# A change to a kernel

A Trainium2 kernel in raw Bass. Each change is traced through the code before it is run; then its result is given, and at the end why.

## The inputs

From the reference program:

~~~python
kernel_name = 'mk_gnn_resnorm_d4_gnn_r16_0c8bf1'
~~~

The reference program's inputs, by name, type and shape:

~~~text
x: float32 [6250, 256]
src: int32 [106250]
dst: int32 [106250]
edge_weight: float32 [106250]
L0_gnn_weight: float32 [256, 256]
L0_gnn_attn_l: float32 [4, 64]
L0_gnn_attn_r: float32 [4, 64]
L1_gnn_W: float32 [256, 256]
L2_gnn_W1: float32 [256, 256]
L2_gnn_b1: float32 [256]
L2_gnn_W2: float32 [256, 256]
L2_gnn_b2: float32 [256]
L3_gnn_W: float32 [256, 256]
~~~

## The kernel

This version passes the check below. Parts that the changes do not touch are left out, as marked.

~~~python
from contextlib import ExitStack
import concourse.bass as bass
from concourse import mybir
F32 = mybir.dt.float32
BF16 = mybir.dt.bfloat16
I32 = mybir.dt.int32
U32 = mybir.dt.uint32
U16 = mybir.dt.uint16
ALU = mybir.AluOpType
ACT = mybir.ActivationFunctionType
AX = mybir.AxisListType
N, D, E = 6250, 256, 106250
P = 128
NBK = 49
LAST = N - (NBK - 1) * P
EC = 831
ETAIL = E - (P - 1) * EC
NCH = E // P + NBK + 1
KC = 896
# ... lines 20 to 26 stand in the diff
class Queues:
    def __init__(self, sems):
        self.sem = sems
        self.n = {e: 0 for e in sems}
        self.dma_n = {}
        self.seen = {e: {} for e in list(sems) + ["sync"]}
        self.code = {e: [] for e in list(sems) + ["sync"]}
    def _waits(self, eng, waits):
        out = []
        for sem, val in waits:
            if self.seen[eng].get(sem, 0) < val:
                self.seen[eng][sem] = val
                out.append((sem, val))
        return out
    def op(self, eng, fn, *waits):
        self.n[eng] += 1
        self.code[eng].append((self._waits(eng, waits), fn, self.sem[eng], 1))
        return (self.sem[eng], self.n[eng])
    def dma(self, eng, fn, sem, *waits):
        self.dma_n[sem] = self.dma_n.get(sem, 0) + 16
        self.code[eng].append((self._waits(eng, waits), fn, sem, 16))
        return (sem, self.dma_n[sem])
    def plain(self, eng, fn, *waits):
        self.code[eng].append((self._waits(eng, waits), fn, None, 0))
    def branch(self, engines, inner, flag, *waits):
        for name in engines:
            def fn(eng, name=name):
# ... lines 54 to 61 stand in the diff
            if sem is not None:
                ins.then_inc(sem, by)
def program(nc, a, out):
    dr = lambda n, s, d=F32: nc.dram_tensor(n, s, d, kind="Internal").ap()
    T0, T1, T2, T3, T4 = (dr("T0", (N, 260)), dr("T1", (N + 1, D)), dr("T2", (N + 1, D)),
# ... lines 67 to 70 left out
    BKD, BKS = dr("BKD", (1, KC), I32), dr("BKS", (1, KC), I32)
    with ExitStack() as ctx:
        sb = lambda n, s, d=F32: ctx.enter_context(nc.sbuf_tensor(n, s, d))
        sem = lambda n: ctx.enter_context(nc.semaphore(n))
        X = sb("X", [P, NBK, D])
        ACC = sb("ACC", [P, NBK, AW])
        iot = sb("iot", [P, P])
        pid = sb("pid", [P, 1])
        ident = sb("ident", [P, P])
# ... lines 80 to 83 left out
        iok = sb("iok", [P, KC], F16)
        W0 = sb("W0", [P, 2, AW])
        W1, W2, W3, W4r = (sb(f"Wt{i}", [P, 2, D]) for i in range(4))
        W4 = W0
        b1, b2 = (sb(f"bc{i}", [P, D]) for i in range(2))
        hb = [sb(f"hb{i}", [P, D]) for i in range(3)]
        atl, atr, wtmp = hb
        keyi = [sb(f"keyi{i}", [P, EC], I32) for i in range(2)]
# ... lines 92 to 96 left out
        sc = [sb(f"sc{i}", [P, KC]) for i in range(2)]
        ti, tj = (t_[:, 0:EC].bitcast(I32) for t_ in sc)
        rk = sb("rk", [P, KC])
        cnt = sb("cnt", [P, NBK])
        s49 = [sb(f"s49{i}", [P, NBK]) for i in range(5)]
        i49 = [sb(f"i49{i}", [P, NBK], I32) for i in range(2)]
        bks7, bkst = sb("bks7", [P, 7]), sb("bkst", [P, 7])
        bki = sb("bki", [P, 7], I32)
        sti = sb("sti", [P, 7], I32)
        scr = sb("scr", [P, 4 * 832])
        big = [sb(f"big{i}", [P, 8 * (P + NBK)], F16) for i in range(2)]
        wD = sb("wD", [P, KC])
        idx = sb("idx", [P, KC], U32)
        dlo = sb("dlo", [P, KC])
        row = sb("row", [1, KC], I32)
        flag = sb("flag", [1, 1], I32)
        srcN = sb("srcN", [P, NBK], I32)
# ... lines 114 to 119 stand in the diff
        M2 = [sb(f"M2{i}", [P, P]) for i in range(2)]
# ... lines 121 to 148 stand in the diff
                lambda t: op(V, lambda e: e.reciprocal(r[1], r[0]), root),
                lambda t: op(V, lambda e: e.tensor_tensor(r[2], r[1], r[1], ALU.mult), t),
                lambda t: op(V, lambda e: e.scalar_tensor_tensor(out=r[3], in0=src, scalar=-0.5, in1=r[2],
                                                                 op0=ALU.mult, op1=ALU.mult), t),
# ... lines 153 to 160 stand in the diff
        io = lambda t_, pat, cm: op(G_, lambda e: e.iota(t_, pat, base=0, channel_multiplier=cm,
                                                         allow_small_or_imprecise_dtypes=True))
# ... lines 163 to 166 left out
        c_iok = io(iok[:, :], [[1, KC]], 0)
# ... lines 168 to 187 left out
        for t_, n_, pad, z in ((LD, "dst", dlo[:, 0:PADN // P].bitcast(I32), z_p1),
                               (LS, "src", wD[:, 0:PADN // P].bitcast(I32), z_p0),
                               (LW, "edge_weight", wD[:, 0:PADN // P], z_p0)):
# ... lines 191 to 193 left out
        l_nodes = []
        for t_, n_ in ((srcN, "src"), (dstN, "dst")):
            l_nodes.append(load(t_[:, 0:48], a[n_][0:48 * P].rearrange("(b p) -> p b", p=P), slow=True))
            l_nodes.append(load(t_[0:LAST, 48:49], a[n_][48 * P:N].rearrange("(p o) -> p o", o=1), z_idx, slow=True))
        l_src = load_edges(keyi[1], a["src"], z_key[1])
        l_we = load_edges(we, a["edge_weight"], z_we)
        l_w = [load(t_[:, :, :], a[n_].rearrange("(t p) d -> p t d", p=P), eng=S)
               for t_, n_ in ((W1, "L1_gnn_W"), (W2, "L2_gnn_W1"), (W3, "L2_gnn_W2"), (W4r, "L3_gnn_W"))]
        l_b = [load(t_[:, :], a[n_].rearrange("(o d) -> o d", o=1).to_broadcast([P, D]), eng=S)
               for t_, n_ in ((b1, "L2_gnn_b1"), (b2, "L2_gnn_b2"))]
        z_rows = [load(t_[0:1, :], wD[0:1, 0:D], z_p0, eng=S) for t_ in (T1, T2, T3, T4)]
# ... lines 205 to 207 left out
        for t in range(2):
            for col, at in ((256, atr), (260, atl)):
                m_ = op(V, lambda e, t=t, at=at: e.tensor_tensor(wtmp[:, :], W0[:, t, 0:D], at[:, :], ALU.mult),
# ... lines 211 to 217 stand in the diff
            n = len(use["ph"])
            w_ph = [use["ph"][n - 2]] if n >= 2 else []
            for t in range(2):
                mt = op(T, lambda e, t=t: e.matmul(ph[:, 0:width], xt[:, t, :], Wt[:, t, 0:width],
                                                  start=t == 0, stop=t == 1), cp, *w_ph)
            use["xt"].append(mt)
            use["ph"].append(evac(ph, mt))
        def project(src_ap, Wt, width, ready, evac):
            n = len(use["pt"])
            pt, ph, xt = PT[n % 2], PH[n % 2], xT[n % 3]
            w_pt = [use["pt"][n - 2]] if n >= 2 else []
            op(T, lambda e: e.transpose(pt[:, 0:P], src_ap[:, 0:P], ident[:, :]), c_id, *ready, *w_pt)
            tr = op(T, lambda e: e.transpose(pt[:, P:2 * P], src_ap[:, P:2 * P], ident[:, :]))
# ... lines 231 to 236 stand in the diff
            return tr
        def rows_of(b):
            return LAST if b == NBK - 1 else P
        def split(key, lk, guard, op=op):
            t = op(V, lambda e: e.tensor_scalar(ti[:, :], key[:, :], 7, None, ALU.logical_shift_right), *lk, *guard)
# ... lines 242 to 248 stand in the diff
                w_ = [counts[b - 2]] if b >= 2 else []
                counts.append(op(V, lambda e, b=b: e.tensor_scalar(
# ... lines 251 to 257 left out
            v = op(V, lambda e: e.tensor_copy(s49[0][:, :], i49[1][:, :]), v)
            incl = op(V, lambda e: e.tensor_tensor_scan(s49[1][:, :], s49[0][:, :], zb[:, 0:NBK], 0.0, ALU.add, ALU.add), v, c_zb)
# ... lines 260 to 265 stand in the diff
                le, s49[1][:, :].unsqueeze(1).to_broadcast([P, 7, NBK]),
                kio[:, :].unsqueeze(2).to_broadcast([P, 7, NBK]), ALU.is_le), incl, c_kio)
# ... lines 268 to 281 left out
        def slots(res, op=op, after=[]):
# ... lines 283 to 293 left out
        def degrees(res, bank, after, lag=1):
            groups, mms = [], []
            def products(n):
                x2, ol, oh, c0, g = groups[n]
                for i in range(g):
                    c = c0 + i
                    m_ = op(T, lambda e, ol=ol, oh=oh, i=i, c=c: e.matmul(
                        bank[:, 0:NBK], ol[:, :, i], oh[:, :, i], start=c == 0, stop=c == EC - 1), x2, *after)
                mms.append(m_)
            for n, c0 in enumerate(range(0, EC, 8)):
                g = min(8, EC - c0)
                B = big[n % 2]
                ol = B[:, 0:g * P].rearrange("p (j g) -> p j g", g=g)
                oh = B[:, 8 * P:8 * P + g * NBK].rearrange("p (j g) -> p j g", g=g)
                free = [mms[n - 2]] if n >= 2 else []
                op(V, lambda e, ol=ol, c0=c0, g=g: e.tensor_tensor(
                    ol, irep[:, :, 0:g], lof[:, c0:c0 + g].unsqueeze(1).to_broadcast([P, P, g]), ALU.is_equal),
                    *free, *after, c_rep)
                x2 = op(V, lambda e, oh=oh, c0=c0, g=g: e.tensor_tensor(
                    oh, irep[:, 0:NBK, 0:g], hi[:, c0:c0 + g].unsqueeze(1).to_broadcast([P, NBK, g]), ALU.is_equal))
                groups.append((x2, ol, oh, c0, g))
                if n >= lag:
                    products(n - lag)
                yield 0.95
            for n in range(len(groups) - lag, len(groups)):
                products(n)
            res["deg"] = mms[-1]
        def finish(gen):
            for _ in gen:
                pass
# ... lines 324 to 332 left out
        for b in range(T0_FIRST):
# ... lines 334 to 340 stand in the diff
        for t_, dram, i32 in ((KD, LD, 1), (KS, LS, 1), (KW, LW, 0)):
            for t in range(7):
                s_ = dma(G_, lambda e, t_=t_, dram=dram, t=t: e.indirect_dma_start(
                    t_[:, t * P:(t + 1) * P], None, dram,
                    bass.IndirectOffsetOnAxis(ap=sti[:, t:t + 1].bitcast(U32), axis=0)), s_sl, rD["starts"], *l_pad)
        deg = degrees(rD, PA[3], hk)
# ... lines 347 to 350 left out
        t0_done = [t0_st[0], t0_st[1]]
        g0 = []
# ... lines 353 to 362 stand in the diff
        v = op(V, lambda e: e.tensor_scalar(degI[:, :], degI[:, :], 1.0, None, ALU.max), v2)
        v = rsqrt_all(d1, degI[:, :], v)
        k1 = op(V, lambda e: e.tensor_tensor(d1[:, :], d1[:, :], dk[:, :], ALU.mult), v2, v)
# ... lines 366 to 370 left out
        msk = op(V, lambda e: e.tensor_tensor(v3(rk[:, :]), v3(scf[1]), bt7, ALU.is_equal), v, *rD["free"])
# ... lines 372 to 378 left out
        fl = op(V, lambda e: e.tensor_scalar(flag[:, :], PA[0][0:1, 0:1], float(E), None, ALU.is_equal), pt_)
        l_row = []
        bkl = load(BKD.rearrange("o (p t) -> (o p) t", t=7), bki[:, :], rD["bki"])
        cps = []
        for i, (src_, dst_, tk) in enumerate(((scf[0], idx[:, :], val), (scf[1], dlo[:, :], lv), (KW, wD[:, :], wv))):
            for h, (ta, tb) in enumerate(((0, 4), (4, 7))):
                bank = PA[(2 * i + h) % 3 + 1]
                g_ = [cps[2 * i + h - 3]] if 2 * i + h >= 3 else [rD["free"][1], k1]
                for t in range(ta, tb):
                    tr = op(T, lambda e, t=t, ta=ta, bank=bank, src_=src_: e.transpose(
                        bank[:, (t - ta) * P:(t - ta + 1) * P], src_[:, t * P:(t + 1) * P], ident[:, :]), tk, *g_)
# ... lines 390 to 396 stand in the diff
            small, ready, tok = [], [], {}
            def tiny():
# ... lines 399 to 413 stand in the diff
                    h["t"] = h["parts"](h.get("t"))
                small.extend([first, lambda: None, part, part, part, part, last])
# ... lines 416 to 431 stand in the diff
                if step >= NBK:
                    tiny()
                    tiny()
# ... lines 435 to 446 stand in the diff
                return do
# ... lines 448 to 457 left out
        hfree = {}
        heads = lambda t_: t_.rearrange("p (h d) -> p h d", h=4)
# ... lines 460 to 508 stand in the diff
                    cost = next(background, None)
                    if cost is None:
                        background = None
                    else:
# ... lines 513 to 543 stand in the diff
        rF = {"base": rD["base"], "free": []}
        pay = scr[:, 0:2 * EC].rearrange("p (c o) -> p c o", o=2)
        adr = scr[:, 2 * EC:3 * EC].bitcast(I32)
        zf = o2(V, lambda e: e.memset(scr[:, 0:2 * NCH], 0.0))
        zd = load(SLOTD.rearrange("(p k) o -> p (k o)", p=P), scr[:, 0:2 * NCH], zf, queue=fb)
        finish(slots(rF, op=o2, after=hk2))
# ... lines 550 to 569 left out
        v = o2(V, lambda e: e.tensor_scalar(idxi, idxi, 7, None, ALU.logical_shift_right), v)
# ... lines 571 to 582 stand in the diff
            f = op(V, lambda e: e.tensor_scalar(sc[0][:, 0:EC], keyi[0][:, :], 1.0, 128.0, ALU.add, ALU.mult), rS["slots"])
            f = op(V, lambda e: e.tensor_tensor(A_, sc[0][:, 0:EC], lof[:, :], ALU.add), f)
            f = op(V, lambda e: e.tensor_copy(ti, A_), f)
            yield 2.0
            f = op(V, lambda e: e.tensor_scalar(tj, ti, 1023, None, ALU.bitwise_and), f)
            f = op(V, lambda e: e.tensor_copy(B_, tj), f)
            f = op(V, lambda e: e.tensor_scalar(tj, ti, 10, None, ALU.logical_shift_right), f)
            f = op(V, lambda e: e.tensor_copy(A_, tj), f)
            yield 2.5
            f = op(V, lambda e: e.tensor_copy(ti, rk[:, 0:EC]), f)
            f = op(V, lambda e: e.tensor_scalar(tj, ti, 127, None, ALU.bitwise_and), f)
            f = op(V, lambda e: e.tensor_copy(L_, tj), f)
            yield 2.5
# ... lines 596 to 620 stand in the diff
            rS["n"] = op(V, lambda e: e.tensor_scalar(npv, pv, -1.0, None, ALU.mult), rS["pay"], rS.get("p0", rS["pay"]))
            L_, K_ = (scr[:, i * 832:i * 832 + EC] for i in (2, 3))
            oh = [big[i][:, 0:NCH] for i in range(2)]
# ... lines 624 to 634 stand in the diff
                rd.append(op(V, lambda e, c=c: e.tensor_scalar(oh[c % 2], iok[:, 0:NCH], K_[:, c:c + 1], None,
                                                               ALU.is_equal), *free))
                v = op(S, lambda e, c=c: e.activation(ab[c % 2][:, :], iot[:, :], ACT.Abs, bias=L_[:, c:c + 1], scale=-1.0),
                       *(w0 if c < 2 else [rl[c - 2]]))
                rl.append(op(S, lambda e, c=c: e.activation(ol[c % 2], ab[c % 2][:, :], ACT.Relu, bias=pv[:, c:c + 1],
                                                            scale=npv[:, c:c + 1]), v, *free))
                if c >= 1:
# ... lines 642 to 700 stand in the diff
        block.vector(lambda e: q.run("vector", e))
# ... lines 702 to 718 left out
~~~

## The check

Each version is built for the chip and then run in the instruction-level simulator with its race detector on. The run must end, and the outputs must be finite and agree with the reference within bounds. A version can fail by a data race, a semaphore race, a deadlock, NaN or inf, wrong values, a read of memory that it has not written, or a refusal by the build. The simulator fills memory that was never written with NaN and refuses most reads of bytes that still belong to an earlier tile.

## Change 1, to the kernel above

~~~diff
--- before.py
+++ after.py
@@ -20,7 +20,10 @@
 PADN = (KC - E // P + 1) * P
 AW = 264
 EPS = 1e-5
-NG, NM, NA = 7, 4, 4
+NG, NM = 7, 4
+NCF, PER_BLOCK, SLACK = 860, 17.5, 2.5
+GROUPS = [0, 7, 14, 21, 28, 35, 42, 46, 49]
+GROUP_OF = [sum(b >= g for g in GROUPS[1:]) for b in range(NBK)]
 UNSLOTTED = float(127 + 128 * 1000)
 F16 = mybir.dt.float16
 T0_FIRST = 20
@@ -54,8 +57,55 @@
                 with eng.If(eng.value_load(flag, min_val=0, max_val=1) < 1):
                     inner.run(name, eng)
             self.plain(name, fn, *waits)
+    def either(self, flag, versions, keep, *waits):
+        before = (dict(self.n), dict(self.dma_n), {e: dict(v) for e, v in self.seen.items()})
+        copy_ = lambda d: {k: list(v) if isinstance(v, list) else v for k, v in d.items()}
+        kept = [copy_(d) for d in keep]
+        whole, made = self.code, []
+        for version in versions:
+            self.n, self.dma_n = dict(before[0]), dict(before[1])
+            self.seen = {e: dict(v) for e, v in before[2].items()}
+            for d, k_ in zip(keep, kept):
+                d.clear()
+                d.update(copy_(k_))
+            self.code = {e: [] for e in whole}
+            version()
+            made.append((self.n, self.dma_n, self.seen, self.code))
+        (n0, m0, e0, _), (n1, m1, e1, _) = made
+        self.n = {e: max(n0[e], n1[e]) for e in n0}
+        for n_, _, _, code in made:
+            for e in n_:
+                rest = self.n[e] - n_[e]
+                if rest:
+                    at = max(i for i, c in enumerate(code[e]) if c[2] is self.sem[e])
+                    w_, fn, sem_, by = code[e][at]
+                    code[e][at] = (w_, fn, sem_, by + rest)
+        self.dma_n = {**m0, **m1}
+        assert all(m0[s_] == m1[s_] for s_ in m0 if s_ in m1)
+        self.seen = {e: {s_: min(v, e1[e].get(s_, 0)) for s_, v in e0[e].items()} for e in e0}
+        last = {self.sem[e]: self.n[e] for e in self.n}
+        def settle(x):
+            if isinstance(x, list):
+                return [settle(y) for y in x]
+            if isinstance(x, tuple) and len(x) == 2 and x[0] in last and x[1] > before[0][by_sem[x[0]]]:
+                return (x[0], last[x[0]])
+            return x
+        by_sem = {self.sem[e]: e for e in self.n}
+        for d in keep:
+            for k_ in d:
+                d[k_] = settle(d[k_])
+        self.code = whole
+        for name in whole:
+            def fn(eng, name=name):
+                with eng.If(eng.value_load(flag, min_val=0, max_val=1) < 1):
+                    self.play(made[0][3][name], eng)
+                with eng.Else():
+                    self.play(made[1][3][name], eng)
+            self.plain(name, fn, *waits)
     def run(self, name, eng):
-        for waits, fn, sem, by in self.code[name]:
+        self.play(self.code[name], eng)
+    def play(self, code, eng):
+        for waits, fn, sem, by in code:
             for s, v in waits:
                 eng.wait_ge(s, v)
             ins = fn(eng)
@@ -114,6 +164,8 @@
         dstN = sb("dstN", [P, NBK], I32)
         degI, degS = sb("degI", [P, NBK]), sb("degS", [P, NBK])
         d1, d2, d3, dk = (sb(f"d{i}", [P, NBK]) for i in range(4))
+        vpe = sb("vpe", [P, NBK])
+        late_, okD, okS = sb("late", [P, 1]), sb("okD", [1, 1], I32), sb("okS", [1, 1], I32)
         G = [sb(f"G{i}", [P, D + 1]) for i in range(NG)]
         M = [sb(f"M{i}", [P, P]) for i in range(NM)]
         xT = [sb(f"xT{i}", [P, 2, P]) for i in range(3)]
@@ -121,28 +173,32 @@
         st = sb("st", [P, NBK, 6])
         mv = sb("mv", [P, NBK, 2])
         rstd, nmr = sb("rstd", [P, NBK]), sb("nmr", [P, NBK])
-        rq = [sb(f"rq{i}", [P, NBK]) for i in range(4)]
+        rq, rqs = ([sb(f"{n_}{i}", [P, NBK]) for i in range(4)] for n_ in ("rq", "rqs"))
         al = sb("al", [P, NBK, 4])
         alb = sb("alb", [P, NBK, 4])
         amx = sb("amx", [P, NBK])
         tot = sb("tot", [P, 1])
-        PA = [ctx.enter_context(nc.psum_tensor(f"PA{i}", [P, 512], F32)) for i in range(NA)]
+        PA = [ctx.enter_context(nc.psum_tensor(f"PA{i}", [P, 512], F32)) for i in range(4)]
         PT = [ctx.enter_context(nc.psum_tensor(f"PT{i}", [P, 512], F32)) for i in range(2)]
         PH = [ctx.enter_context(nc.psum_tensor(f"PH{i}", [P, 512], F32)) for i in range(2)]
         q = Queues({e: sem(f"s_{e}") for e in ("vector", "scalar", "tensor", "gpsimd")})
         fb = Queues({e: sem(f"f_{e}") for e in ("vector", "scalar", "tensor", "gpsimd")})
         op, dma = q.op, q.dma
         V, S, T, G_ = "vector", "scalar", "tensor", "gpsimd"
-        s_g = [sem(f"s_g{i}") for i in range(NG)]
         s_st = [sem(f"s_st{i}") for i in range(2)]
         s_sD, s_out, s_sl = sem("s_sD"), sem("s_out"), sem("s_sl")
-        s_l0 = [sem(f"s_l0{i}") for i in range(7)]
+        s_l0 = [sem(f"s_l0{i}") for i in range(len(GROUPS) - 1)]
         ndma = [0]
+        sems_ = {}
+        def by_name(n_):
+            if n_ not in sems_:
+                sems_[n_] = sem(n_)
+            return sems_[n_]
         def load(dst, src, *waits, eng="sync", slow=False, queue=None):
             ndma[0] += 1
             return (queue or q).dma(eng, lambda e: e.dma_start(dst, src, allow_slow_non_contiguous=slow),
-                                    sem(f"s_ld{ndma[0]}"), *waits)
-        def rsqrt(dst, src, sl, tok):
+                                    by_name(f"s_ld{ndma[0]}"), *waits)
+        def rsqrt(dst, src, sl, tok, rq=rq):
             r = [t_[:, sl] for t_ in rq]
             root = op(S, lambda e: e.activation(r[0], src, ACT.Sqrt), tok)
             parts = [
@@ -153,8 +209,8 @@
                 lambda t: op(V, lambda e: e.scalar_tensor_tensor(out=dst[:, sl], in0=r[3], scalar=1.5, in1=r[1],
                                                                  op0=ALU.add, op1=ALU.mult), t)]
             return lambda t: parts.pop(0)(t)
-        def rsqrt_all(dst, src, tok):
-            part, t = rsqrt(dst, src, slice(0, NBK), tok), None
+        def rsqrt_all(dst, src, tok, rq=rq):
+            part, t = rsqrt(dst, src, slice(0, NBK), tok, rq), None
             for _ in range(4):
                 t = part(t)
             return t
@@ -211,7 +267,7 @@
                         l_w0, *l_at, *wa)
                 wa = [op(V, lambda e, t=t, col=col: e.tensor_reduce(
                     W0[:, t, col:col + 4], wtmp[:, :].rearrange("p (h d) -> p h d", h=4), AX.X, ALU.add), m_)]
-        use = {"pt": [], "ph": [], "xt": []}
+        use = {"pt": [], "ph": [], "xt": [], "tr": []}
         held = []
         def multiply():
             xt, ph, Wt, width, cp, evac = held.pop(0)
@@ -231,6 +287,7 @@
             w_xt = [use["xt"][n - 3]] if n >= 3 else []
             cp = op(S, lambda e: e.copy(xt[:, :, :].rearrange("p t n -> p (t n)"), pt[:, 0:2 * P]), tr, *w_xt)
             use["pt"].append(cp)
+            use["tr"].append(tr)
             if held:
                 multiply()
             held.append((xt, ph, Wt, width, cp, evac))
@@ -242,7 +299,7 @@
             t1 = op(V, lambda e: e.tensor_copy(hi[:, :], ti[:, :]), t)
             t2 = op(V, lambda e: e.tensor_scalar(tj[:, :], key[:, :], 127, None, ALU.bitwise_and))
             return [t1, op(V, lambda e: e.tensor_copy(lof[:, :], tj[:, :]), t2)]
-        def chunk_map(res, banks, key_tok, guard, op=op, starts=False):
+        def chunk_map(res, banks, key_tok, guard, ok, op=op, starts=False):
             b0, b1_ = banks
             counts = []
             for b in range(NBK):
@@ -260,6 +317,10 @@
             v = op(V, lambda e: e.tensor_tensor(s49[2][:, :], s49[1][:, :], s49[0][:, :], ALU.subtract), incl)
             v = op(V, lambda e: e.tensor_scalar(s49[3][:, :], s49[2][:, :], 128.0, -1.0, ALU.mult, ALU.add), v)
             res["base"] = op(V, lambda e: e.tensor_tensor(s49[4][:, :], b0[:, 0:NBK], s49[3][:, :], ALU.add), v, p1)
+            u = op(V, lambda e: e.scalar_tensor_tensor(out=cnt[:, :], in0=iot[:, 0:NBK], scalar=-PER_BLOCK, in1=s49[1][:, :],
+                                                       op0=ALU.mult, op1=ALU.add), incl, p1, p2)
+            u = op(V, lambda e: e.tensor_reduce(late_[:, :], cnt[:, :], AX.X, ALU.max), u)
+            res["ok"] = op(V, lambda e: e.tensor_scalar(ok[:, :], late_[0:1, :], PER_BLOCK + SLACK, None, ALU.is_le), u)
             yield 2.0
             le = rk[:, 0:7 * NBK].rearrange("p (t b) -> p t b", t=7)
             u = op(V, lambda e: e.tensor_tensor(
@@ -334,7 +395,7 @@
             t0_block(b)
         hk = split(keyi[0], l_dst, [])
         rD = {}
-        finish(chunk_map(rD, (PA[0], PA[1]), hk, [], starts=True))
+        finish(chunk_map(rD, (PA[0], PA[1]), hk, [], okD, starts=True))
         KD, KS = (scr[:, i * KC:(i + 1) * KC].bitcast(I32) for i in range(2))
         KW = scr[:, 2 * KC:3 * KC]
         sl = []
@@ -353,10 +414,10 @@
         for b in range(NBK):
             dma(G_, lambda e, b=b: e.indirect_dma_start(
                 ACC[:, b, 0:260], None, T0, bass.IndirectOffsetOnAxis(ap=dstN[:, b:b + 1].bitcast(U32), axis=0)),
-                s_l0[b // 7], *t0_done, *l_nodes)
+                s_l0[GROUP_OF[b]], *t0_done, *l_nodes)
             g0.append(dma(G_, lambda e, b=b: e.indirect_dma_start(
                 al[:, b, :], None, TL, bass.IndirectOffsetOnAxis(ap=srcN[:, b:b + 1].bitcast(U32), axis=0)),
-                s_l0[b // 7], *t0_done, *l_nodes))
+                s_l0[GROUP_OF[b]], *t0_done, *l_nodes))
         finish(deg)
         v = op(V, lambda e: e.tensor_copy(degI[:, :], PA[3][:, 0:NBK]), rD["deg"])
         v2 = op(V, lambda e: e.tensor_scalar(dk[:, :], degI[:, :], 0.0, None, ALU.is_gt), v)
@@ -390,7 +451,7 @@
                 dv = dst_.rearrange("p (k t) -> p t k", t=7)[:, ta:tb, :]
                 cps.append(op(V, lambda e, dv=dv, bank=bank, ta=ta, tb=tb: e.tensor_copy(
                     dv, bank[:, 0:(tb - ta) * P].rearrange("p (t k) -> p t k", k=P)), tr, *l_pad, *z_rows))
-        def transition(stages, then, more=[], before=None):
+        def transition(stages, then, before=None):
             stages = stages + [
                 lambda b, tok: op(V, lambda e: e.bn_stats(st[:, b, :], X[:, b, :]), tok),
                 lambda b, tok: op(V, lambda e: e.bn_aggr(mv[:, b, :], st[:, b, :]), tok)]
@@ -399,15 +460,15 @@
                 if small:
                     small.pop(0)()
             def normalize(g, stt):
-                s7 = slice(7 * g, 7 * g + 7)
+                sg = slice(GROUPS[g], GROUPS[g + 1])
                 h = {}
                 def first():
-                    t = op(V, lambda e: e.tensor_scalar(dk[:, s7], mv[:, s7, 1], EPS, None, ALU.add), stt, *more)
-                    h["parts"] = rsqrt(rstd, dk[:, s7], s7, t)
+                    t = op(V, lambda e: e.tensor_scalar(vpe[:, sg], mv[:, sg, 1], EPS, None, ALU.add), stt)
+                    h["parts"] = rsqrt(rstd, vpe[:, sg], sg, t)
                 def last():
-                    t = op(V, lambda e: e.scalar_tensor_tensor(out=nmr[:, s7], in0=mv[:, s7, 0], scalar=-1.0,
-                                                               in1=rstd[:, s7], op0=ALU.mult, op1=ALU.mult), h["t"])
-                    for b in range(7 * g, 7 * g + 7):
+                    t = op(V, lambda e: e.scalar_tensor_tensor(out=nmr[:, sg], in0=mv[:, sg, 0], scalar=-1.0,
+                                                               in1=rstd[:, sg], op0=ALU.mult, op1=ALU.mult), h["t"])
+                    for b in range(GROUPS[g], GROUPS[g + 1]):
                         ready.append((b, op(S, lambda e, b=b: e.activation(
                             X[:, b, :], X[:, b, :], ACT.Identity, bias=nmr[:, b:b + 1], scale=rstd[:, b:b + 1]), t)))
                 def part():
@@ -416,16 +477,20 @@
             done_ = 0
             step = 0
             while done_ < NBK:
-                if before is not None and step % 7 == 0 and step < NBK:
-                    small.extend(before(step // 7 + 1))
+                if before is not None:
+                    for g in range(len(GROUPS) - 1):
+                        if step == before[1](g):
+                            small.extend(before[0](g))
                 for j in reversed(range(len(stages))):
                     b = step - j
                     if 0 <= b < NBK:
+                        yield min(step, NBK - 1)
                         tok[b] = stages[j](b, tok.get(b))
                         tiny()
-                        if j == len(stages) - 1 and b % 7 == 6:
-                            normalize(b // 7, tok[b])
+                        if j == len(stages) - 1 and b + 1 in GROUPS:
+                            normalize(GROUP_OF[b], tok[b])
                 if ready:
+                    yield min(step, NBK - 1)
                     then(*ready.pop(0))
                     done_ += 1
                 tiny()
@@ -435,12 +500,11 @@
                 step += 1
         soft = {}
         def softmax(g):
-            if g >= 7:
-                return []
-            s7 = slice(7 * g, 7 * g + 7)
+            s7 = slice(GROUPS[g], GROUPS[g + 1])
+            n7 = GROUPS[g + 1] - GROUPS[g]
             A_, B_ = al[:, s7, :], alb[:, s7, :]
-            bc = lambda t_: t_[:, s7].unsqueeze(2).to_broadcast([P, 7, 4])
-            h = {"t": g0[7 * g + 6]}
+            bc = lambda t_: t_[:, s7].unsqueeze(2).to_broadcast([P, n7, 4])
+            h = {"t": g0[GROUPS[g + 1] - 1]}
             def nxt(eng, fn):
                 def do():
                     h["t"] = soft[g] = op(eng, fn, h["t"])
@@ -460,49 +524,64 @@
         mix = [
             lambda b, tok: op(V, lambda e: e.tensor_tensor(
                 heads(ACC[:, b, 0:D]), heads(ACC[:, b, 0:D]), alb[:, b, :].unsqueeze(2).to_broadcast([P, 4, 64]),
-                ALU.mult), soft[b // 7]),
+                ALU.mult), soft[GROUP_OF[b]]),
             lambda b, tok: op(V, lambda e: e.tensor_reduce(
                 hb[b % 3][:, 0:64], ACC[:, b, 0:D].rearrange("p (h d) -> p d h", h=4), AX.X, ALU.add), tok,
                 *([hfree[b - 3]] if b >= 3 else []))]
+        zeroed = {}
+        def clear(b):
+            if b + 1 in GROUPS:
+                sg = slice(GROUPS[GROUP_OF[b]], b + 1)
+                zeroed[0] = op(V, lambda e: e.memset(ACC[:, sg, 0:D + 1], 0.0), hfree[b])
         def spread(b, tok):
             hfree[b] = op(V, lambda e: e.tensor_tensor(
                 heads(X[:, b, :]), heads(X[:, b, :]), hb[b % 3][:, 0:64].unsqueeze(1).to_broadcast([P, 4, 64]), ALU.add),
                 tok, xt0)
+            clear(b)
             return hfree[b]
         regs = {}
         hist = {"gfree": [], "mfree": [], "afree": []}
-        def aggregate(table, weighted, ready, width=D, background=None, share=0.0):
+        npass = [0]
+        def aggregate(table, weighted, ready, banks, width=D, background=None, share=0.0, chunks=NCH, units=None):
             gs, ms, mm_, adds = [], [], [], []
             credit = 0.0
+            na = len(banks)
+            s_g = [by_name(f"s_g{npass[0]}_{chunks}_{i}") for i in range(NG)]
+            need = None if units is None else next(units)
             def add(k):
                 if k % 4 == 0:
                     def ld(e, k=k):
                         h = (k // 4) % 2
                         if h not in regs:
                             regs[h] = [e.alloc_register(f"bk{h}_{i}") for i in range(4)]
-                        e.load(regs[h], row[0:1, k:k + 4])
+                        e.load(regs[h], rowt[0][0:1, k:k + 4])
                         regs["v"] = [e.snap(r_, min_val=0, max_val=AW * (NBK - 1)) for r_ in regs[h]]
                     q.plain(V, ld, *ready)
                 accf = ACC[:, :, :].rearrange("p b w -> p (b w)")
                 def fn(e, k=k):
                     o = accf[:, bass.ds(regs["v"][k % 4], width)]
-                    return e.tensor_tensor(o, o, PA[k % NA][:, 0:width], ALU.add)
+                    return e.tensor_tensor(o, o, banks[k % na][:, 0:width], ALU.add)
                 adds.append(op(V, fn, mm_[k], *adds[-1:]))
-            for k in range(NCH):
+                hist["added"] = adds[-1]
+            rowt = [row]
+            if "src" in hist:
+                rowt = [rowS]
+            idx_, dlo_ = (idxS, dloS) if "src" in hist else (idx, dlo)
+            for k in range(chunks):
                 gf = [mm_[k - NG]] if k >= NG else hist["gfree"]
                 gs.append(dma(G_, lambda e, k=k: e.indirect_dma_start(
-                    G[k % NG][:, 0:D], None, table, bass.IndirectOffsetOnAxis(ap=idx[:, k:k + 1], axis=0)),
+                    G[k % NG][:, 0:D], None, table, bass.IndirectOffsetOnAxis(ap=idx_[:, k:k + 1], axis=0)),
                     s_g[k % NG], *gf, *ready))
                 mf = [mm_[k - NM]] if k >= NM else hist["mfree"]
                 if weighted:
-                    fn = lambda e, k=k: e.tensor_scalar(M[k % NM][:, :], iot[:, :], dlo[:, k:k + 1], wD[:, k:k + 1],
+                    fn = lambda e, k=k: e.tensor_scalar(M[k % NM][:, :], iot[:, :], dlo_[:, k:k + 1], wD[:, k:k + 1],
                                                         ALU.is_equal, ALU.mult)
                 else:
-                    fn = lambda e, k=k: e.tensor_scalar(M[k % NM][:, :], iot[:, :], dlo[:, k:k + 1], None, ALU.is_equal)
+                    fn = lambda e, k=k: e.tensor_scalar(M[k % NM][:, :], iot[:, :], dlo_[:, k:k + 1], None, ALU.is_equal)
                 ms.append(op(V, fn, *mf, *ready))
-                af = [adds[k - NA]] if k >= NA else hist["afree"]
+                af = [adds[k - na]] if k >= na else hist["afree"]
                 wc = [op(S, lambda e, k=k: e.copy(G[k % NG][:, D:D + 1], wD[:, k:k + 1]), *gf, *ready)] if width > D else []
-                mm_.append(op(T, lambda e, k=k: e.matmul(PA[k % NA][:, 0:width], M[k % NM][:, :], G[k % NG][:, 0:width],
+                mm_.append(op(T, lambda e, k=k: e.matmul(banks[k % na][:, 0:width], M[k % NM][:, :], G[k % NG][:, 0:width],
                                                          start=True, stop=True), gs[k], ms[k], *wc, *af))
                 credit += share
                 while background is not None and credit > 0:
@@ -513,31 +592,60 @@
                         credit -= cost
                 if k >= 2:
                     add(k - 2)
-            add(NCH - 2)
-            add(NCH - 1)
+                    if need is not None and k - 1 >= PER_BLOCK * (need + 1) + SLACK:
+                        need = next(units, None)
+            add(chunks - 2)
+            add(chunks - 1)
             assert background is None
-            hist["gfree"], hist["mfree"], hist["afree"] = [mm_[-1]], [mm_[-1]], [adds[-1]]
-            return adds[-1]
-        def table_from(scale, TAB, Wt, wtok, both=True):
-            toks = []
+            hist["gfree"], hist["mfree"] = [mm_[-1]], [mm_[-1]]
+            hist["afree"] = [adds[-1]] + hist.pop("bank", [])
+            while need is not None:
+                need = next(units, None)
+        def layer(flagAP, ok, end, background=None, **kw):
+            first_load = ndma[0]
+            def version(chunks):
+                ndma[0] = first_load
+                units = end()
+                bg = background() if background is not None else None
+                if chunks == NCH:
+                    aggregate(chunks=NCH, background=bg, **kw)
+                    finish(units)
+                else:
+                    aggregate(chunks=NCF, background=bg, units=units, **kw)
+                if held:
+                    multiply()
+            q.either(flagAP, [lambda: version(NCH), lambda: version(NCF)], [use, hist, rS, tabs], ok)
+            npass[0] += 1
+        tabs = {}
+        def table_from(scale, TAB, Wt, wtok, stok, both=True, stage=False):
+            tabs["toks"] = toks = []
             def make(b, tok, src=None):
                 src = X[:, b, :] if src is None else src
+                dst = G[b % NG][:, 0:D] if stage else ACC[:, b, 0:D]
                 def evac(ph, mt):
+                    w_ = [mt, stok(b)] + ([toks[b - NG]] if stage and b >= NG else [])
                     if b % 2 and both:
-                        t = op(S, lambda e: e.activation(ACC[:, b, 0:D], ph[:, 0:D], ACT.Copy, scale=scale[:, b:b + 1]), mt)
+                        t = op(S, lambda e: e.activation(dst, ph[:, 0:D], ACT.Copy, scale=scale[:, b:b + 1]), *w_)
                     else:
-                        t = op(V, lambda e: e.tensor_scalar(ACC[:, b, 0:D], ph[:, 0:D], scale[:, b:b + 1], None, ALU.mult), mt)
+                        t = op(V, lambda e: e.tensor_scalar(dst, ph[:, 0:D], scale[:, b:b + 1], None, ALU.mult), *w_)
                     r = rows_of(b)
-                    toks.append(dma("sync", lambda e: e.dma_start(TAB[1 + b * P:1 + b * P + r, :], ACC[0:r, b, 0:D]),
+                    toks.append(dma("sync", lambda e: e.dma_start(TAB[1 + b * P:1 + b * P + r, :], dst[0:r, :]),
                                     s_st[b % 2], t))
                     return t
                 return project(src, Wt, D, [tok, *wtok], evac)
-            return toks, make
-        toks, then = table_from(d1, T1, W1, l_w)
+            return make
+        then = table_from(d1, T1, W1, l_w, lambda b: k1, stage=True)
         for f in softmax(0):
             f()
-        transition(mix + [spread], then, [k1], before=softmax)
+        finish(transition(mix + [spread], then, before=(softmax, lambda g: GROUPS[g - 1] if g else -1)))
         multiply()
+        toks = tabs["toks"]
+        for i in range(2):
+            for j in range(2):
+                t = op(T, lambda e, i=i, j=j: e.transpose(PT[i][:, j * P:(j + 1) * P], W4r[:, j, i * P:(i + 1) * P],
+                                                          ident[:, :]), *l_w, *use["pt"][-2:])
+            wt = op(S, lambda e, i=i: e.copy(W4[:, i, 0:D], PT[i][:, 0:D]), t)
+        use["pt"][-2:] = [wt, wt]
         o2 = fb.op
         alld = [toks[-1], toks[-2], cps[-1], fl, k1]
         hk2 = split(keyi[0], [], [], op=o2)
@@ -571,12 +679,13 @@
         fb.plain(V, lambda e: None, v)
         q.branch((V, G_, "sync"), fb, flag[0:1, 0:1], *alld)
         l_row = [load(row[:, :], BKD[:, :], bkl)]
-        zacc = op(V, lambda e: e.memset(ACC[:, :, 0:D + 1], 0.0), *toks[-2:])
         rS = {}
         def by_src():
-            hs = split(keyi[1], l_src, [zacc])
+            w_ = [*cps, k1, *l_row]
+            hs = split(keyi[1], l_src, w_)
             yield 2.0
-            yield from chunk_map(rS, (PH[0], PH[1]), hs, [zacc, use["ph"][-1], use["ph"][-2], k1])
+            bank = [PA[3][:, i * 64:(i + 1) * 64] for i in range(3)]
+            yield from chunk_map(rS, bank[:2], hs, w_, okS)
             rS["bk"] = load(BKS.rearrange("o (p t) -> (o p) t", t=7), bki[:, :], rS["bki"])
             yield from slots(rS)
             A_, B_, L_, K_ = (scr[:, i * 832:i * 832 + EC] for i in range(4))
@@ -596,25 +705,37 @@
             f = op(V, lambda e: e.tensor_scalar(tj, ti, 7, None, ALU.logical_shift_right), f)
             rS["pay"] = op(V, lambda e: e.tensor_copy(K_, tj), f)
             yield 2.0
-            yield from degrees(rS, PH[0], [rS["base"], *hs])
-            v = op(V, lambda e: e.tensor_scalar(degS[:, :], PH[0][:, 0:NBK], 1.0, None, ALU.add), rS["deg"])
-            use["ph"] += [v] * 6
-            use["pt"] += [use["pt"][-2], use["pt"][-1]] * 3
-            use["xt"] += use["xt"][-3:] * 2
-            rS["k3"] = rsqrt_all(d3, degS[:, :], v)
-        done = aggregate(T1, False, [*toks[-2:], *z_rows, *l_row, zacc], width=D + 1, background=by_src(), share=0.42)
-        w_ = op(V, lambda e: e.tensor_scalar(degI[:, :], ACC[:, :, D], 1.0, None, ALU.add), done)
-        v2 = op(V, lambda e: e.tensor_scalar(dk[:, :], degI[:, :], 0.0, None, ALU.is_gt), w_)
-        v3_ = op(V, lambda e: e.tensor_scalar(degI[:, :], degI[:, :], 1e-30, None, ALU.max), v2)
-        v3_ = rsqrt_all(d2, degI[:, :], v3_)
-        k2 = op(V, lambda e: e.tensor_tensor(d2[:, :], d2[:, :], dk[:, :], ALU.mult), v3_)
-        def add_scaled(scale, done_):
+            yield from degrees(rS, bank[2], [rS["base"], *hs])
+            v = op(V, lambda e: e.tensor_scalar(degS[:, :], bank[2][:, 0:NBK], 1.0, None, ALU.add), rS["deg"])
+            hist["bank"] = [v]
+            rS["k3"] = rsqrt_all(d3, degS[:, :], v, rqs)
+        dg = {}
+        def degree(g):
+            sg = slice(GROUPS[g], GROUPS[g + 1])
+            h = {}
+            def start():
+                h["t"] = op(V, lambda e: e.tensor_scalar(degI[:, sg], ACC[:, sg, D], 1.0, None, ALU.add), hist["added"])
+            def mask():
+                h["t"] = op(V, lambda e: e.tensor_scalar(dk[:, sg], degI[:, sg], 0.0, None, ALU.is_gt), h["t"])
+            def floor():
+                h["t"] = op(V, lambda e: e.tensor_scalar(degI[:, sg], degI[:, sg], 1e-30, None, ALU.max), h["t"])
+                h["parts"] = rsqrt(d2, degI[:, sg], sg, h["t"])
+            def part():
+                h["t"] = h["parts"](h["t"])
+            def masked():
+                dg[g] = op(V, lambda e: e.tensor_tensor(d2[:, sg], d2[:, sg], dk[:, sg], ALU.mult), h["t"])
+            return [start, mask, floor, part, part, part, part, masked]
+        def add_scaled(scale):
             return lambda b, tok: op(V, lambda e: e.scalar_tensor_tensor(
                 out=X[:, b, :], in0=ACC[:, b, 0:D], scalar=scale[:, b:b + 1], in1=X[:, b, :],
-                op0=ALU.mult, op1=ALU.add), done_)
-        toks, then = table_from(d2, T2, W2, l_w)
-        transition([add_scaled(d1, done)], then, [k2])
-        multiply()
+                op0=ALU.mult, op1=ALU.add), hist["added"])
+        def end1():
+            then = table_from(d2, T2, W2, l_w, lambda b: dg[GROUP_OF[b]])
+            yield from transition([add_scaled(d1)], then, before=(degree, lambda g: GROUPS[g + 1] - 1))
+        ready1 = [*toks[-2:], *z_rows, *l_row, zeroed[0], *cps, k1]
+        hist["gfree"], hist["afree"] = [toks[-1], toks[-2]], [*cps, k1]
+        layer(okD[0:1, 0:1], rD["ok"], end1, by_src, table=T1, weighted=False, ready=ready1, banks=PA[0:3], width=D + 1,
+              share=0.43)
         def permute(piece, out_):
             pv = scr[:, piece * 832:piece * 832 + EC]
             npv = rk[:, 0:EC]
@@ -624,11 +745,11 @@
             ol = [big[i][:, NCH:NCH + P] for i in range(2)]
             ab = M2
             rd, rl, mms = [], [], []
-            w0 = [use["pt"][-1], use["pt"][-2], rS["pay"], rS["deg"], c_iok, rS["n"]]
+            w0 = [*hist["afree"], rS["pay"], rS["deg"], c_iok, rS["n"]]
             def products(c):
-                op(T, lambda e: e.matmul(PT[0][:, 0:512], ol[c % 2], oh[c % 2][:, 0:512], start=c == 0, stop=c == EC - 1),
+                op(T, lambda e: e.matmul(PA[2][:, 0:512], ol[c % 2], oh[c % 2][:, 0:512], start=c == 0, stop=c == EC - 1),
                    rd[c], rl[c])
-                mms.append(op(T, lambda e: e.matmul(PT[1][:, 0:NCH - 512], ol[c % 2], oh[c % 2][:, 512:NCH],
+                mms.append(op(T, lambda e: e.matmul(PA[3][:, 0:NCH - 512], ol[c % 2], oh[c % 2][:, 512:NCH],
                                                     start=c == 0, stop=c == EC - 1)))
             for c in range(EC):
                 free = [mms[c - 2]] if c >= 2 else w0
@@ -642,59 +763,68 @@
                     products(c - 1)
                 yield 1.0
             products(EC - 1)
-            e1 = op(S, lambda e: e.copy(out_[:, 0:512], PT[0][:, 0:512]), mms[-1])
-            e1 = op(S, lambda e: e.copy(out_[:, 512:NCH], PT[1][:, 0:NCH - 512]))
+            e1 = op(S, lambda e: e.copy(out_[:, 0:512], PA[2][:, 0:512]), mms[-1])
+            e1 = op(S, lambda e: e.copy(out_[:, 512:NCH], PA[3][:, 0:NCH - 512]))
             rS[f"p{piece}"] = e1
-            use["pt"] += [e1] * 6
-            use["ph"] += [use["ph"][-2], use["ph"][-1]] * 3
-            use["xt"] += use["xt"][-3:] * 2
-        done = aggregate(T2, True, [*toks[-2:], *z_rows], background=permute(0, sc[0]), share=1.0)
-        toks, then = table_from(d2, T3, W3, l_w, both=False)
-        tr, hv = [], {}
-        def hidden(b):
-            h_ = hb[b % 3]
-            v = op(V, lambda e: e.scalar_tensor_tensor(out=h_[:, :], in0=ACC[:, b, 0:D], scalar=d2[:, b:b + 1],
-                                                       in1=b1[:, :], op0=ALU.mult, op1=ALU.add),
-                   done, *l_b, *([tr[b - 3]] if b >= 3 else []))
-            hv[b] = op(S, lambda e: e.activation(h_[:, :], h_[:, :], ACT.Relu), v)
-        hidden(0)
-        hidden(1)
-        for b in range(NBK):
-            if b + 2 < NBK:
-                hidden(b + 2)
-            tr.append(then(b, hv[b], hb[b % 3][:, :]))
-        multiply()
-        done = aggregate(T3, True, [*toks[-2:], *z_rows], background=permute(1, sc[1]), share=1.0)
-        v = op(V, lambda e: e.scalar_tensor_tensor(out=rk[:, 0:NCH], in0=sc[0][:, 0:NCH], scalar=1024.0, in1=sc[1][:, 0:NCH],
-                                                   op0=ALU.mult, op1=ALU.add), rS["p0"], rS["p1"])
-        idxs = idx[:, 0:NCH].bitcast(I32)
-        v = op(V, lambda e: e.tensor_copy(idxs, rk[:, 0:NCH]), v, done)
-        v1 = op(V, lambda e: e.tensor_scalar(dlo[:, 0:NCH].bitcast(I32), idxs, 127, None, ALU.bitwise_and), v)
-        v2 = op(V, lambda e: e.tensor_copy(dlo[:, 0:NCH], dlo[:, 0:NCH].bitcast(I32)), v1)
-        v3_ = op(V, lambda e: e.tensor_scalar(idxs, idxs, 7, None, ALU.logical_shift_right), v1)
-        rdS = [v2, v3_, load(row[:, :], BKS[:, :], rS["bk"], done)]
+            hist["bank"] = [e1]
+        halves = [PA[i][:, j * D:(j + 1) * D] for i in range(2) for j in range(2)]
+        def end2():
+            then = table_from(d2, T3, W3, l_w, lambda b: k1, both=False)
+            tr, hv = [], {}
+            def hidden(b):
+                h_ = hb[b % 3]
+                v = op(V, lambda e: e.scalar_tensor_tensor(out=h_[:, :], in0=ACC[:, b, 0:D], scalar=d2[:, b:b + 1],
+                                                           in1=b1[:, :], op0=ALU.mult, op1=ALU.add),
+                       hist["added"], *l_b, *([tr[b - 3]] if b >= 3 else []))
+                hv[b] = op(S, lambda e: e.activation(h_[:, :], h_[:, :], ACT.Relu), v)
+            for b in range(NBK + 2):
+                if b < NBK:
+                    yield b
+                    hidden(b)
+                if b >= 2:
+                    yield min(b, NBK - 1)
+                    tr.append(then(b - 2, hv[b - 2], hb[(b - 2) % 3][:, :]))
+        layer(okD[0:1, 0:1], rD["ok"], end2, lambda: permute(0, sc[0]), table=T2, weighted=True,
+              ready=tabs["toks"][-2:], banks=halves, share=1.0)
+        idxS, dloS = scr[:, 0:NCH].bitcast(U32), scr[:, NCH:2 * NCH]
+        rowS = scr[0:1, 2 * NCH:3 * NCH].bitcast(I32)
+        def contents():
+            yield from permute(1, sc[1])
+            w_ = [rS["p0"], rS["p1"]]
+            v = op(V, lambda e: e.scalar_tensor_tensor(out=rk[:, 0:NCH], in0=sc[0][:, 0:NCH], scalar=1024.0,
+                                                       in1=sc[1][:, 0:NCH], op0=ALU.mult, op1=ALU.add), *w_)
+            yield 1.0
+            idxs, dlos = idxS.bitcast(I32), dloS.bitcast(I32)
+            v = op(V, lambda e: e.tensor_copy(idxs, rk[:, 0:NCH]), v)
+            yield 1.0
+            v1 = op(V, lambda e: e.tensor_scalar(dlos, idxs, 127, None, ALU.bitwise_and), v)
+            yield 1.0
+            v2 = op(V, lambda e: e.tensor_copy(dloS, dlos), v1)
+            yield 1.0
+            v3_ = op(V, lambda e: e.tensor_scalar(idxs, idxs, 7, None, ALU.logical_shift_right), v1)
+            rS["src"] = [v2, v3_, load(rowS, BKS[0:1, 0:NCH], rS["bk"], *w_)]
+            yield 1.0
         def biased(b, tok):
             return op(V, lambda e: e.scalar_tensor_tensor(out=hb[b % 3][:, :], in0=ACC[:, b, 0:D], scalar=d2[:, b:b + 1],
-                                                          in1=b2[:, :], op0=ALU.mult, op1=ALU.add), done, tr[-1],
-                      *([hv[("r", b - 3)]] if b >= 3 else []))
+                                                          in1=b2[:, :], op0=ALU.mult, op1=ALU.add), hist["added"],
+                      *([use["br"][b - 3]] if b >= 3 else [*use["tr"][-1:]]))
         def add_relu(b, tok):
-            hv[("r", b)] = op(V, lambda e: e.scalar_tensor_tensor(
+            t = op(V, lambda e: e.scalar_tensor_tensor(
                 out=X[:, b, :], in0=hb[b % 3][:, :], scalar=0.0, in1=X[:, b, :], op0=ALU.max, op1=ALU.add), tok)
-            return hv[("r", b)]
-        for i in range(2):
-            for j in range(2):
-                t = op(T, lambda e, i=i, j=j: e.transpose(PA[i][:, j * P:(j + 1) * P], W4r[:, j, i * P:(i + 1) * P],
-                                                          ident[:, :]), *l_w, *hist["afree"])
-            wt = op(S, lambda e, i=i: e.copy(W4[:, i, 0:D], PA[i][:, 0:D]), t)
-        hist["afree"] = hist["afree"] + [wt]
-        toks, then = table_from(d3, T4, W4, [wt])
-        transition([biased, add_relu], then, [rS["k3"]])
-        multiply()
-        done = aggregate(T4, False, [*toks[-2:], *z_rows, *rdS])
+            use["br"].append(t)
+            return t
+        def end3():
+            use["br"] = []
+            then = table_from(d3, T4, W4, [wt], lambda b: rS["k3"])
+            yield from transition([biased, add_relu], then)
+        layer(okD[0:1, 0:1], rD["ok"], end3, contents, table=T3, weighted=True,
+              ready=tabs["toks"][-2:], banks=halves, share=1.0)
         def store(b, tok):
             r = rows_of(b)
             dma("sync", lambda e: e.dma_start(out[b * P:b * P + r, :], X[0:r, b, :]), s_out, tok)
-        transition([add_scaled(d3, done)], store)
+        hist["src"] = True
+        layer(okS[0:1, 0:1], rS["ok"], lambda: transition([add_scaled(d3)], store), table=T4, weighted=False,
+              ready=[*tabs["toks"][-2:], *rS["src"]], banks=halves)
         q.plain("sync", lambda e: e.wait_ge(s_out, q.dma_n[s_out]), *l_we, *l_src, *l_pad)
         block = ctx.enter_context(nc.Block())
         block.sync(lambda e: q.run("sync", e))
~~~

### Trace

1. Inventory, hunk by hunk.
- Constants: NA goes; NCF=860, PER_BLOCK, SLACK and eight GROUPS arrive.
- `Queues`: `either` records two programs under a flag; `play` emits them.
- SBUF: vpe, late, okD, okS and rqs are new.
- Semaphores: `s_l0` has 8 entries, loads use `by_name`, and the `s_g` sets are named per pass and per chunk count.
- `rsqrt` takes rq; `project` records `use["tr"]`; `chunk_map` writes an ok flag.
- `transition` becomes a generator over GROUPS; softmax follows GROUPS; `clear` zeroes ACC by group.
- `aggregate` takes banks, chunks and units; `layer` wraps it.
- `table_from` can stage in G; the W4 transposes move to PT.
- `by_src` uses three slices of PA[3]; `permute` uses PA[2] and PA[3]; layers 2 to 4 use `halves` of PA[0] and PA[1]; idxS, dloS and rowS lie in scr.

2. Are 860 chunks enough? The flag demands max(incl[b] - 17.5b) <= 20, so incl[b] <= 17.5(b+1)+2.5. At b=48 this is 860. After `add(k - 2)`, chunks 0..k-2 are added, which is k-1 chunks, and `k - 1 >= PER_BLOCK * (need + 1) + SLACK` releases block `need`. Block 0 needs 20 chunks; block 24 needs 440; block 48 needs 860 and is released only after the loop. The counts agree.

3. Does `either` leave consistent counters? Each version starts from `before`. The shorter one gets `by + rest` on its last increment of each engine. Engine tokens above their `before` counts in use, hist and rS move to `last`. Waits inside the shorter version name its own earlier values. `seen` takes the minimum. Load names repeat through `ndma[0] = first_load`, with equal totals asserted, and gather semaphores differ by chunk count. The settled values close this.

4. Softmax groups: soft[g] must be complete before `mix` reads it. softmax(7) enters at step 42 and block 46 reads it at step 46. Steps 42 to 45 call `tiny` six times each, 24 calls. softmax(1) enters at step 0 and has about 32 calls before step 7. The softmax list is left out. Gather totals are also right: g0 at a group's last block is the total of that group's semaphore.

5. Clearing ACC: at b=6 the memset covers blocks 0..6, columns 0..256, after hfree[6]. The mix reads of those blocks precede it by tokens, and soft[0] ends the attention column reads. T1 rows no longer sit in ACC, because `stage=True` sends them to G. `ready1` contains `zeroed[0]`, the last memset on V.

6. Degree: degree(g) enters at step GROUPS[g+1]-1, and its `start` runs after a yield of that step, so `hist["added"]` covers column D for the group. normalize(g) joins the same FIFO two steps later, so `dg[g]` exists when `evac` calls `stok(b)`. Its use of rq precedes the normalize use by tokens, and by_src has rqs. No hole is found.

7. Staging in G needs its own reuse guard. The lines are `w_ = [mt, stok(b)] + ([toks[b - NG]] if stage and b >= NG else [])` and the store `dma("sync", ..., s_st[b % 2], t)`. What can satisfy that wait? Let B0 and B1 be the earlier totals of the two semaphores. Blocks 0,2,4,6 use s_st[0], reaching B0+16, +32, +48, +64. Evac 7 rewrites G[0] and waits s_st[0] >= B0+16. Before it, the evacs of blocks 2, 4 and 6 can have let their stores go too, since each waits only on its own t. All four stores may be in flight on one semaphore.
The Trainium skill's DMA page says that each engine's +1 arrives independently, that completion is not FIFO per issuing engine, and that two in-flight DMAs sharing a semaphore can satisfy the earlier one's wait. The early increments of block 2's store can therefore meet B0+16 while store 0 still reads G[0].
Middle trip, b=24: the wait is toks[17] on s_st[1], at B1+144. Stores 19, 21 and 23 share s_st[1] and may be outstanding. Last trip, b=48: toks[41], with 43, 45 and 47 sharing.
Does another wait order store b-5 after store b-7? Evac b-5 waits toks[b-12], an older store. The sync store waits only on t. Nothing closes it. The wait can be met by different increments, and behind it lies a possible overwrite of G.

8. Do the printed gathers share this shape? s_g[k%7] is reused only after mm_[k-7], which waited for that gather, so there is one in flight. The toks[-2:] waits are for totals. Only step 7's wait is intermediate. How T0's staging uses s_st is left out.

9. PSUM halves: `halves` is PA0 left, PA0 right, PA1 left, PA1 right. The matmul of chunk 0 writes PA0[0:256]; add(0) reads it after mm_0. The matmul of chunk 1 writes PA0[256:512] and waits on gs[1], ms[1] and af, where af is hist["afree"], not adds[0]. For k=833, after `permute` has ended, af is adds[829], while add(832) may be reading the same bank. The PSUM page says TensorE writing and VectorE reading one bank and quadrant collide even at disjoint columns. This is a second fault, a bank conflict, from layer 2 onward. Layer 1 uses whole banks PA[0:3].

10. `by_src` slices: base and the prefix matmuls share PA[3], but the p1 and p2 lines are left out. Degrees wait on rS["base"] before using bank[2], and V reads it after rS["deg"].

11. scr reuse: idxS covers 0:880, dloS 880:1760 and rowS 1760:2640, over pay, L_ and K_. All writes wait for p1, which follows mms[-1] and hence the rd and rl reads. Register loads wait on rS["src"]. Ordered.

12. W4=W0: the copy follows transposes on the in-order T queue after the T0 matmuls, so old reads of W0 are over. hb at layer 3 waits on use["tr"][-1:] for b<3 and then on br[b-3]. SBUF growth is about 1.2 KiB, and the total cannot be formed.

13. Weighing: two faults stand. The staged T1 store wait (step 7) comes first in program order, and nothing orders the increments on its semaphore. The half-bank sharing (step 9) comes a layer later. The forecast is a semaphore race at the G staging wait. The remaining doubt is whether the checker treats stores of one queue as ordered and PSUM by bytes, in which case the version could pass.

Verdict before the run: it fails with a semaphore race (chance of passing: 32 in 100).

### Result

The version failed with a semaphore race.

~~~text
SemaphoreRace: Activation (I-81147) waits for semaphore $108 s_st0 >= 800, which can be met by SP (I-226) (incremented it to 800) and also by SP (I-238) (incremented it to 848): on hardware the wait may pass after either.
~~~

## Trying a fix

Step 7 found this. The message's Activation wait is an odd block's evac waiting for `toks[b - NG]` on `s_st0` >= 800. I-226 is that store. I-238, at 848, lies three 16-count stores later: `b - 5`, `b - 3` and `b - 1`. Each G slot needs its own semaphore, and later consumers need all seven totals.

~~~diff
--- before.py
+++ after.py
@@ -631,5 +631,5 @@
                     r = rows_of(b)
                     toks.append(dma("sync", lambda e: e.dma_start(TAB[1 + b * P:1 + b * P + r, :], dst[0:r, :]),
-                                    s_st[b % 2], t))
+                                    by_name(f"s_stage{b % NG}") if stage else s_st[b % 2], t))
                     return t
                 return project(src, Wt, D, [tok, *wtok], evac)
@@ -648,5 +648,5 @@
         use["pt"][-2:] = [wt, wt]
         o2 = fb.op
-        alld = [toks[-1], toks[-2], cps[-1], fl, k1]
+        alld = [*toks[-NG:], cps[-1], fl, k1]
         hk2 = split(keyi[0], [], [], op=o2)
         rF = {"base": rD["base"], "free": []}
@@ -733,6 +733,6 @@
             then = table_from(d2, T2, W2, l_w, lambda b: dg[GROUP_OF[b]])
             yield from transition([add_scaled(d1)], then, before=(degree, lambda g: GROUPS[g + 1] - 1))
-        ready1 = [*toks[-2:], *z_rows, *l_row, zeroed[0], *cps, k1]
-        hist["gfree"], hist["afree"] = [toks[-1], toks[-2]], [*cps, k1]
+        ready1 = [*toks[-NG:], *z_rows, *l_row, zeroed[0], *cps, k1]
+        hist["gfree"], hist["afree"] = toks[-NG:], [*cps, k1]
         layer(okD[0:1, 0:1], rD["ok"], end1, by_src, table=T1, weighted=False, ready=ready1, banks=PA[0:3], width=D + 1,
               share=0.43)
~~~

Evac b now waits for the previous store on its own slot's semaphore before the next one can issue, so one store per semaphore is in flight. The last seven tokens are the totals of all seven semaphores, which covers the whole of T1. The patch adds seven semaphores to a count that cannot be formed. The half-bank sharing of step 9 remains and may now show if the check follows PSUM by bank, as may other faults in the later layers. Chance of passing: 66 in 100.

The patched version failed with a data race.

~~~text
PsumBankConflict: PSUM bank conflict (core 0): DVE READ(PA1) and the earlier PE WRITE(PA1) both use PSUM bank 1, partitions 0-31, and nothing orders them: the earlier instruction is PE instruction #5810 and engine DVE is only synchronized with PE instructions through #5807. Two engines may not access one 2048-byte PSUM bank within the same 32-partition quadrant at the same time, reads included and whether or not their bytes overlap (here partitions 0-127 on PE and 0-127 on DVE): the bank is one single-ported RAM per partition and the hardware does not arbitrate. On trn2 the NEFF runs to completion and NRT reports TRAINIUM_NC_ERROR_TYPE_PSUM_COLLISION (NRT_EXEC_COMPLETED_WITH_ERR, code 1004), a colliding read can return corrupted data and a colliding Activation or DVE write is mostly dropped; measured for every pairing of a PE write, an Activation read or write and a DVE read or write in one block, clean across quadrants and across banks. Order the two with a semaphore wait, or put them on different banks. (neuron-cc's scheduler fences such pairs, in a pass concourse does not run; Til
~~~

### A second try, on top of the first

The first fault is gone and the one of step 9 now shows; the earlier patch left it open. A DVE read of PA1 is ordered only after PE #5807, while PE #5810 writes that bank. `halves` puts chunks 2j and 2j+1 in one bank. In layer 2 or 3, one chunk's matmul, likely two matmuls of `products`, and the next chunk's matmul make the distance of three. Behind the last `rd` of `permute`, `add(k)` for even k waits for `mm_[k]` alone, so `mm_[k + 1]` may write the other half during the read. Conversely an even `mm_[k]` names `adds[k - 4]`, but its wait for `ms[k]`, which DVE issues after `adds[k - 3]`, covers that add too. A repair can hand over each bank as a pair: read after the pair's second matmul, rewrite after the previous pair's second add. `permute` occupies PA[2] and PA[3], so spare whole banks are lacking there.

~~~diff
--- before.py
+++ after.py
@@ -547,4 +547,5 @@
             credit = 0.0
             na = len(banks)
+            pair = int(na == 4)
             s_g = [by_name(f"s_g{npass[0]}_{chunks}_{i}") for i in range(NG)]
             need = None if units is None else next(units)
@@ -562,5 +563,5 @@
                     o = accf[:, bass.ds(regs["v"][k % 4], width)]
                     return e.tensor_tensor(o, o, banks[k % na][:, 0:width], ALU.add)
-                adds.append(op(V, fn, mm_[k], *adds[-1:]))
+                adds.append(op(V, fn, mm_[k | pair], *adds[-1:]))
                 hist["added"] = adds[-1]
             rowt = [row]
@@ -580,5 +581,5 @@
                     fn = lambda e, k=k: e.tensor_scalar(M[k % NM][:, :], iot[:, :], dlo_[:, k:k + 1], None, ALU.is_equal)
                 ms.append(op(V, fn, *mf, *ready))
-                af = [adds[k - na]] if k >= na else hist["afree"]
+                af = [adds[k - na + pair * (1 - k % 2)]] if k >= na else hist["afree"]
                 wc = [op(S, lambda e, k=k: e.copy(G[k % NG][:, D:D + 1], wD[:, k:k + 1]), *gf, *ready)] if width > D else []
                 mm_.append(op(T, lambda e, k=k: e.matmul(banks[k % na][:, 0:width], M[k % NM][:, :], G[k % NG][:, 0:width],
~~~

For halves, `add(k - 2)` at even k waits for `mm_[k - 1]`, and `mm_[k]` waits for `adds[k - 3]`. Both were recorded earlier, so no cycle of waits arises. Both chunk counts, 860 and 880, are even, so every partner exists. Layer 1 has three banks and keeps its waits. No space or semaphore is added. Layers 3 and 4 may still hide a fault of their own, which holds the chance down. Chance of passing: 77 in 100.

The patched version passed the check.

The run confirms both patches together under the check; the patched version was not run on a chip. The two patches cure the faults: each G slot has its own semaphore, and each shared bank is handed over as a pair. An even chunk's add gives up its overlap with the next chunk's matmul. Layer 4, without `permute`, could use whole banks PA[0] to PA[3]. The first patch was run by itself only up to the bank conflict, and no run tested its three hunks one by one.

## Why change 1 failed

Two rules decide. By the Trainium skill's DMA page, the 16 engines finish independently, so increments of two stores in flight on one semaphore can fill the earlier one's count. Before the change, T1's stores read a separate `ACC[:, b, 0:D]` for each block, and the printed waits on them were for final totals, which no increment of a later store can fill early.

By the Trainium skill's PSUM page, two engines may not access one bank and quadrant at once, even at disjoint columns. Before the change, chunk k had the whole bank `PA[k % NA]`, and `permute` used PT, so waits on `mm_[k]` and `adds[k - NA]` were enough.

A chip could be harmed by either fault: an evacuation may overwrite G[0] while store 0 still reads it, putting wrong rows in T1, and a colliding read of a bank may return wrong data. Neither was run on a chip.

The trace in hindsight. The forecast was right: step 7 named the wait that failed. Step 9 was right too. Its second fault showed in the second run, once the semaphore race was gone, and the patched version orders each pair of half-bank chunks.

One number cannot be checked from the print: step 12, "SBUF growth is about 1.2 KiB". The printed new tensors (vpe, late, okD, okS, four rqs) hold 196+4+4+4+784 = 992 bytes per partition. Each rounded up to 32 bytes, they would take 1,216, about 1.2 KiB; the rounding used here is not printed.

Steps 4, 8 and 10 touched left-out lines and said so; step 5 relied on the softmax lines left out without saying so. Both doubts of step 13 are settled: the check does not take stores of one queue as completing in order, and between different engines it follows PSUM by bank and quadrant, not by bytes.

To carry over. When a change stages stores through a ring of buffers, compare the ring length with the number of semaphores: a reuse wait for a non-final store is sound only if the increments of every later store on that semaphore are ordered after the wait or after the increments that it counts. When it splits a PSUM bank between chunks, order the accesses of different engines by bank and quadrant, not by half.
